# A change to a kernel

A Trainium2 kernel in raw Bass. Each change is traced through the code before it is run; then its result is given, and at the end why.

## The inputs

From the reference program:

~~~python
kernel_name = 'mk_flamingo_gated_d1_seqx_r8_5c1ed3'
~~~

The reference program's inputs, by name, type and shape:

~~~text
x: float32 [32, 128, 128]
ctx_1024: float32 [32, 128, 128]
mask_BxSxS2_bk1: bool [32, 128, 128]
g_xattn: float32 [1]
g_ffn: float32 [1]
L0_xattn_Wq: float32 [128, 128]
L0_xattn_bq: float32 [128]
L0_xattn_Wk: float32 [128, 128]
L0_xattn_bk: float32 [128]
L0_xattn_Wv: float32 [128, 128]
L0_xattn_bv: float32 [128]
L0_xattn_Wo: float32 [128, 128]
L0_xattn_bo: float32 [128]
L0_ffn_Wg: float32 [128, 8]
L0_ffn_bg: float32 [8]
L0_ffn_Wt: float32 [128, 1]
L0_ffn_bt: float32 [1]
L0_ffn_W1: float32 [8, 128, 512]
L0_ffn_b1: float32 [8, 512]
L0_ffn_W2: float32 [8, 512, 128]
L0_ffn_b2: float32 [8, 128]
~~~

## The kernel

This version passes the check below. Parts that the changes do not touch are left out, as marked.

~~~python
from contextlib import ExitStack
import concourse.bass as bass
from concourse import mybir
F32 = mybir.dt.float32
F32R = mybir.dt.float32r
BF16 = mybir.dt.bfloat16
U8 = mybir.dt.uint8
I32 = mybir.dt.int32
ALU = mybir.AluOpType
ACT = mybir.ActivationFunctionType
AX = mybir.AxisListType
P = 128
B, S, D = 32, 128, 128
H, HD = 16, 8
E, FF = 8, 512
TOK = B * S
GB = 2
GT = GB * S
NG = B // GB
SLABS, ROWS = 4, 4
# ... lines 21 to 28 left out
NGATE = E + 1
EPS = 1e-5
SCALE = float(HD) ** -0.5
# ... lines 32 to 43 stand in the diff
    n_nxt = len(order) - n_prv - n_cur
    at = present.index(what) + 1
    if cur is None and prv is None:
        return at
    if cur is None:
        return n_nxt * NG + n_cur * NG + n_prv * (NG - 1) + at
    if nxt is None:
        return n_nxt * NG + n_cur * (NG - 1) + n_prv * (NG - 2) + at
# ... lines 52 to 59 stand in the diff
    phase_b = ExitStack()
    with ctx:
        def sb(name, shape, dt, stack=ctx):
            return stack.enter_context(nc.sbuf_tensor(name, shape, dt))
        def sem(name):
            return ctx.enter_context(nc.semaphore(name))
        x_all = sb("x_all", [P, B, D], F32)
        x2_high = sb("x2_high", [P, TOK], F32R)
        x2_low = sb("x2_low", [P, TOK], F32R)
# ... lines 69 to 72 left out
        ident = sb("ident_sb", [P, P], F32)
        ident_b = sb("ident_b", [P, P], BF16)
        gates = sb("gates", [P, 2], F32)
        tanh_g = sb("tanh_g", [P, 2], F32)
        def sa(name, shape, dt):
            return sb(name, shape, dt, phase_a)
        k_masked = sa("k_masked", [P, SLABS, ROWS, GT], F32R)
        q_masked = sa("q_masked", [P, SLABS, ROWS, GT], F32R)
        k_stack = sa("k_stack", [P, SLABS, GT], F32R)
        q_stack = sa("q_stack", [P, SLABS, GT], F32R)
        k_cur = sa("k_cur", [P, SLABS, GT], F32R)
        probs = sa("probs", [P, 2, 8 * S], F32)
        v_pad = sa("v_pad", [P, GB, H, 32], F32)
        ctx_sb = sa("ctx_sb", [P, GB, D], F32)
        xn = sa("xn", [P, GB, D], F32)
        xT_high = sa("xT_high", [P, GT], F32R)
# ... lines 89 to 95 stand in the diff
        masked_ident = sa("masked_ident", [P, P], BF16)
        wqk_raw = probs[:, 0, 0:2 * SLABS * P]
        wv_raw = probs[:, 1, 0:P]
        wqk_high = sa("wqk_high", [P, 2 * SLABS * P], F32R)
        wqk_low = sa("wqk_low", [P, 2 * SLABS * P], F32R)
        wv_high = sa("wv_high", [P, P], F32R)
        wv_low = sa("wv_low", [P, P], F32R)
        wo_sb = sa("wo_sb", [P, P], F32)
        bqk = sa("bqk", [P, 2 * SLABS], F32)
        bqk_low = sa("bqk_low", [P, 2 * SLABS], F32)
        low_rows = sa("low_rows_sb", [P, 2 * SLABS], F32)
        bv_row = sa("bv_row", [P, P], F32)
        bo_row = sa("bo_row", [P, P], F32)
        bg_row = sa("bg_row", [P, NGATE], F32)
        wg_sb = sa("wg_sb", [P, NGATE], F32)
# ... lines 111 to 115 left out
        neg_max = sa("neg_max", [P, GB, H], F32)
        max_parts = sa("max_parts", [P, GB, 2 * H], F32R)
        maxT = sa("maxT", [2 * H, GT], F32R)
        headsT = sa("headsT", [P, GB, 2 * P], F32)
        sums_r = sa("sums_r", [P, GB * H], F32)
        merged = sa("merged", [P, GB * H, HD], F32)
        mergedT = sa("mergedT", [P, GT], F32)
        x_biased = sa("x_biased", [P, GB, D], F32)
# ... lines 124 to 126 left out
        x2n = sa("x2n", [P, GB, D], F32)
        x2T = sa("x2T_sb", [P, GT], F32)
        w_raw = sa("w_raw", [P, 512], F32)
        logits = sa("logits", [P, B, NGATE], F32)
# ... lines 131 to 145 left out
        weighted = sbb("weighted", [P, 2, BT], F32)
        yT = sbb("yT", [P, BT], F32)
        y_out = sbb("y_out", [P, TPB, D], F32)
# ... lines 149 to 156 stand in the diff
        ps_w = psum_b.enter_context(nc.psum_tensor("ps_w", [P, BT], F32))
        ps_t = psum_b.enter_context(nc.psum_tensor("ps_t", [P, TPB, D], F32))
        ps_y = psum_b.enter_context(nc.psum_tensor("ps_y", [P, 2, BT], F32))
        psum_b.close()
        psum_g = ExitStack()
        ps_wT = psum_g.enter_context(nc.psum_tensor("ps_wT", [P, 4, 1024], BF16))
        psum_g.close()
        x_in = sem("x_in")
        x_rest_in = sem("x_rest_in")
        waited = sem("waited")
        wts_in = sem("wts_in")
        ctx_in = sem("ctx_in")
# ... lines 169 to 171 left out
        const_pool = sem("const_pool")
# ... lines 173 to 178 left out
        ln1_done = sem("ln1_done")
        pad_done = sem("pad_done")
        xn_scaled = sem("xn_scaled")
# ... lines 182 to 189 stand in the diff
        pv_done = [sem("pv0_done"), sem("pv1_done")]
        headsT_done = sem("headsT_done")
        km_in = sem("km_in")
        kcur_in = sem("kcur_in")
        qm_in = sem("qm_in")
        max_in = sem("max_in")
        maxhigh_done = sem("maxhigh_done")
        max_done = sem("max_done")
        recip_done = sem("recip_done")
        merged_done = sem("merged_done")
        biased_done = sem("biased_done")
# ... lines 201 to 205 left out
        x2n_done = sem("x2n_done")
        x2T_done = sem("x2T_done")
        x2high_done = sem("x2high_done")
        x2low_done = sem("x2low_done")
# ... lines 210 to 231 left out
        block = ctx.enter_context(nc.Block())
        N_WTS = 14 * 16
        def settle(eng):
# ... lines 235 to 247 stand in the diff
            if not (isinstance(n, int) and n <= 0):
                eng.wait_ge(s, n)
        def fill_T(cur, b):
            return cur * (2 * GB) + (GB + b + 1)
        def fill_N(cur, b):
            return b + 1 if cur is None else cur * (2 * GB) + (2 * GB + b + 1)
        def natural_over(group):
            return group * (2 * GB) + GB
        def loop(eng, body):
# ... lines 257 to 273 left out
        def _(sp):
# ... lines 275 to 287 left out
            sp.dma_start(bo_row[:], a["bo"].partition_broadcast(P)).then_inc(wts_in, 16)
            sp.dma_start(wo_sb[:], a["woT"]).then_inc(wts_in, 16)
            sp.dma_start(wg_sb[:], a["wg"]).then_inc(wts_in, 16)
            sp.dma_start(bg_row[:], a["bg"].partition_broadcast(P)).then_inc(wts_in, 16)
# ... lines 292 to 294 left out
            sp.dma_start(x_all[:, GB:, :], a["x"][GB * S:, :].rearrange("(b p) d -> p b d", p=P)).then_inc(x_rest_in, 16)
            def body(prv, cur, nxt):
                it = (prv, cur, nxt)
# ... lines 298 to 309 stand in the diff
                        settle(sp)
                    else:
                        sp.wait_ge(pad_done, 2)
# ... lines 313 to 321 stand in the diff
                        settle(sp)
                    sp.dma_start(k_cur[:].bitcast(F32), k_stack[:].bitcast(F32)).then_inc(kcur_in, 16)
                    for r in range(ROWS):
                        rows = slice(32 * r, 32 * r + 24)
                        sp.dma_start(q_masked[rows, :, r, :].bitcast(F32), q_stack[rows, :, :].bitcast(F32)).then_inc(qm_in, 16)
                    dyn = prv is not None and not isinstance(prv, int)
                    ahead = cur + 2 if dyn else nxt + 1
                    at = bass.ds(ahead, 1) if dyn else ahead
                    misc_wait_full(sp, "ctxT", it)
                    settle(sp)
                    sp.dma_start(ctx_sb[:], ctx_v[at]).then_inc(ctx_in, 16)
# ... lines 333 to 346 left out
        def _(pool):
# ... lines 348 to 353 left out
            for n, (lo, hi) in enumerate(((0, GB), (GB, B))):
                pool.wait_ge(ln1_aggr, hi)
                nc.gpsimd.tensor_scalar(rstd[:, lo:hi], mean_var[:, lo:hi, 1], EPS, 1.0, ALU.add, ALU.mult).then_inc(ln1_pool, 1)
# ... lines 357 to 359 left out
                nc.gpsimd.tensor_tensor(shift[:, lo:hi], mean_var[:, lo:hi, 0], rstd[:, lo:hi], ALU.mult).then_inc(ln1_pool, 1)
                pool.wait_ge(ln1_pool, 4 * n + 3)
                nc.gpsimd.tensor_scalar(shift[:, lo:hi], shift[:, lo:hi], -1.0, 0.0, ALU.mult, ALU.add).then_inc(ln1_pool, 1)
                pool.wait_ge(ln1_pool, 4 * n + 4)
                if n == 0:
                    for b in range(GB):
                        nc.gpsimd.tensor_scalar(xn[:, b, :], x_all[:, b, :], rstd[:, b:b + 1], shift[:, b:b + 1],
                                                ALU.mult, ALU.add).then_inc(xn_done, 1)
                    pool.wait_ge(wts_in, N_WTS)
# ... lines 369 to 380 stand in the diff
                                                ALU.mult).then_inc(xn_scaled, 1)
                        pool.wait_ge(xn_scaled, cur + 1)
# ... lines 383 to 388 stand in the diff
                    nc.gpsimd.tensor_tensor(rstd2[:], rstd2[:], power[:, 0:GB], ALU.pow).then_inc(rstd2_done, 1)
                if nxt is not None:
                    if cur is not None:
                        pool.wait_ge(scores_full[1], natural_over(cur))
                        settle(pool)
# ... lines 394 to 403 stand in the diff
                    pool.wait_ge(wsplit_high, nxt + 1)
                    settle(pool)
                    nc.gpsimd.tensor_tensor(w_low[:, bass.ds(nxt, 1), :], w_raw[:],
                                            w_high[:, bass.ds(nxt, 1), :].bitcast(F32), ALU.subtract).then_inc(wsplit_done, 1)
                    if cur is not None:
# ... lines 409 to 414 stand in the diff
            pool.wait_ge(x2high_done, NG)
            nc.gpsimd.memset(expert_wT[:], 0.0).then_inc(wT_zeroed, 1)
            nc.gpsimd.dma_start(sel_words[:], a["sel"]).then_inc(sel_in, 16)
            pool.wait_ge(sel_in, 16)
            nc.gpsimd.tensor_copy(sel[:].rearrange("p e m -> p (e m)"), sel_words[:].bitcast(U8)).then_inc(sel_done, 1)
            def body_b(g):
                for e in range(1, E):
# ... lines 422 to 424 left out
                    nc.gpsimd.tensor_tensor(yT[:], yT[:], weighted[:, e % 2, :], ALU.add).then_inc(added, 1)
            loop_b(pool, body_b)
        @block.scalar
        def _(act):
            act.wait_ge(wts_in, N_WTS)
            nc.scalar.activation(tanh_g[:], gates[:], ACT.Tanh).then_inc(qk_w_done, 1)
            nc.scalar.activation(wqk_high[:, SLABS * P:], wqk_raw[:, SLABS * P:], ACT.Copy).then_inc(qk_w_done, 1)
            nc.scalar.activation(wqk_high[:, 0:SLABS * P], wqk_raw[:, 0:SLABS * P], ACT.Copy).then_inc(qk_w_done, 1)
            nc.scalar.activation(wv_high[:], wv_raw, ACT.Copy).then_inc(qk_w_done, 1)
            nc.scalar.activation(ident_b[:], ident[:], ACT.Copy).then_inc(const_act, 1)
            nc.scalar.activation(masked_ident[:], ident[:], ACT.Copy, scale=MASKED).then_inc(const_act, 1)
            def exp_half(cur, b, u):
                act.wait_ge(scores_full[u], fill_T(cur, b))
                wait_count(act, pv_done[u], cur * GB + b)
                nc.scalar.activation(probs[:, u, :], scores[:, 2 * u:2 * u + 2, :].rearrange("p a c -> p (a c)"),
# ... lines 440 to 476 stand in the diff
            nc.scalar.activation(g_thr[:], logits[:, :, E], ACT.Exp, scale=-1.0).then_inc(g_act, 1)
            act.wait_ge(wT_zeroed, 1)
            for q in range(4):
                act.wait_ge(g_full, q + 1)
                nc.scalar.activation(expert_wT[0:3 * E, 1024 * q:1024 * (q + 1)], ps_wT[0:3 * E, q, :], ACT.Copy).then_inc(g_copied, 1)
            wait_spare_loads(act)
            def body_b(g):
                for j in range(CH):
# ... lines 485 to 487 left out
                    nc.scalar.activation(h_sb[:, j % HBUF, :], ps_h[:, j % 4, :], ACT.Gelu_apprx_tanh,
                                         bias=b1_sb[:, j:j + 1]).then_inc(h_done, 1)
# ... lines 490 to 495 left out
        def _(dve):
            def ln1(lo, hi):
                for t in range(lo, hi):
                    nc.vector.bn_stats(stats[:, t, :], x_all[:, t, :]).then_inc(ln1_stats, 1)
                for t in range(lo, hi):
                    dve.wait_ge(ln1_stats, t + 1)
                    nc.vector.bn_aggr(mean_var[:, t, :], stats[:, t, :]).then_inc(ln1_aggr, 1)
# ... lines 503 to 505 left out
            ln1(0, GB)
            dve.wait_ge(wts_in, N_WTS)
            nc.vector.tensor_tensor(bqk_low[:], bqk[:], low_rows[:], ALU.mult).then_inc(bias_low_done, 1)
            dve.wait_ge(qk_w_done, 4)
            nc.vector.tensor_tensor(wqk_low[:], wqk_raw, wqk_high[:].bitcast(F32), ALU.subtract).then_inc(qk_w_done, 1)
            nc.vector.tensor_tensor(wv_low[:], wv_raw, wv_high[:].bitcast(F32), ALU.subtract).then_inc(qk_w_done, 1)
            def max_half(cur, b, u):
                dve.wait_ge(scores_full[u], fill_N(cur, b))
                nc.vector.tensor_reduce(neg_max[:, b, 8 * u:8 * u + 8],
                                        scores[:, 2 * u:2 * u + 2, :].rearrange("p a (r k) -> p (a r) k", k=S),
# ... lines 516 to 549 stand in the diff
                        settle(dve)
                        t = bass.ds(prv * GB + b, 1)
# ... lines 552 to 599 stand in the diff
                    settle(dve)
                    nc.vector.bn_aggr(mean_var2[:, b, :], stats2[:, b, :]).then_inc(aggr2_done, 1)
                dve.wait_ge(aggr2_done, prv * GB + GB)
                nc.vector.tensor_scalar(rstd2[:], mean_var2[:, :, 1], EPS, None, ALU.add).then_inc(var2_done, 1)
            loop(dve, body)
            steps = [0]
            def step(ins):
                steps[0] += 1
                ins.then_inc(g_dve, 1)
                dve.wait_ge(g_dve, steps[0])
            wide = [P, B, E]
# ... lines 611 to 649 left out
            def body_b(g):
                def high(j):
                    dve.wait_ge(h_done, g * CH + (j + 1))
                    wait_count(dve, w2_done, g * CH + (j - HBUF + 1))
                    V.tensor_copy(h_high[:, j % HBUF, :], h_sb[:, j % HBUF, :]).then_inc(high2_done, 1)
# ... lines 655 to 659 left out
                for j in range(CH):
                    if j + 1 < CH:
                        high(j + 1)
                    low(j)
                    if j == 2 and not (isinstance(g, int) and g == 0):
# ... lines 665 to 671 left out
        @block.tensor
        def _(pe):
# ... lines 674 to 773 stand in the diff
                    dst = scores[:, s, :].rearrange("p (r q) -> p r q", r=ROWS)
                    mm(dst, k_cur[:, s, b * S:(b + 1) * S], q_masked[:, s, :, b * S:(b + 1) * S], start=True, stop=False)
                    ins = mm(dst, mask_cur[:, b, :], masked_ident[:].unsqueeze(1).to_broadcast([P, ROWS, P]),
                             start=False, stop=True)
                ins.then_inc(scores_full[u], 1)
            def values(cur, b, k):
                pe.wait_ge(scores_read[k], fill_T(cur, b))
                if k == 0:
                    wait_count(pe, headsT_done, (cur - 1) * GB + (b + 1))
                for o in range(2):
                    for t in range(4):
                        hh = 2 * t + o
# ... lines 786 to 807 stand in the diff
            pe.wait_ge(g_dve, 20)
            for q in range(4):
                for k in range(8):
                    ins = nc.tensor.transpose(ps_wT[0:3 * E, q, k * P:(k + 1) * P], w_parts[:, 8 * q + k, :], ident_b[:])
                ins.then_inc(g_full, 1)
# ... lines 813 to 815 left out
            pe.wait_ge(x2low_done, NG)
            pe.wait_ge(x2high_done, NG)
            def second(g, j):
# ... lines 819 to 823 left out
                dst = ps_y[:, e % 2, :]
                cols = slice(f * P, (f + 1) * P)
# ... lines 826 to 828 left out
            def untranspose(g):
                pe.wait_ge(added, (g + 1) * (E - 1))
                wait_count(pe, t_read, g)
                for t in range(TPB):
                    ins = nc.tensor.transpose(ps_t[:, t, :], yT[:, t * P:(t + 1) * P], ident[:])
                ins.then_inc(t_full, 1)
            def body_b(g):
                for j in range(CH):
# ... lines 837 to 839 left out
                    cols = slice(f * P, (f + 1) * P)
# ... lines 841 to 855 left out
def kernel(**inputs):
# ... lines 857 to 860 left out
    def stack(w, axis_last):
        w = w.reshape(SLABS, ROWS, HD, axis_last)
        out = np.zeros((SLABS, ROWS, COMBOS, HD, axis_last), w.dtype)
        for c in range(3):
            out[:, :, c] = w
# ... lines 866 to 872 stand in the diff
    sel = np.zeros((P, E, P), np.uint8)
    for e in range(E):
        for j in range(3):
            sel[E * j + e, e, :] = 1
    w2 = v["L0_ffn_W2"].reshape(E, FC, P, D).transpose(0, 2, 1, 3).reshape(E, P, FC * D)
    arrays = {
        "x": v["x"].reshape(TOK, D),
        "ctx": v["ctx_1024"].reshape(TOK, D),
        "mask": v["mask_BxSxS2_bk1"].view(np.int32),
        "wqk": np.concatenate([stack(v["L0_xattn_Wq"], D).T, stack(v["L0_xattn_Wk"], D).T], 1),
        "bqk": np.concatenate([bk.reshape(SLABS, P), bq.reshape(SLABS, P)], 0).T,
# ... lines 884 to 909 left out
~~~

## The check

Each version is built for the chip and then run in the instruction-level simulator with its race detector on. The run must end, and the outputs must be finite and agree with the reference within bounds. A version can fail by a data race, a semaphore race, a deadlock, NaN or inf, wrong values, a read of memory that it has not written, or a refusal by the build. The simulator fills memory that was never written with NaN and refuses most reads of bytes that still belong to an earlier tile.

## Change 1, to the kernel above

~~~diff
--- before.py
+++ after.py
@@ -32,12 +32,16 @@
 MASKED = -(2.0 ** 126)
 MAX_THRESHOLD = 0.125
 NW = 2 * E
-BANK0 = ["xT", "p0", "p2", "p3", "p5", "p7", "heads"]
-BANK1 = ["ctxT", "p1", "max", "p4", "p6", "v", "merged", "wo", "x2T", "gate"]
+BANKS = [["max", "p23", "x2T", "gate", "merged"],
+         ["ctxT", "p01", "p67", "heads"],
+         ["xT", "p45", "v", "wo"]]
 OF_CUR = {"max", "heads", "merged", "wo"}
 OF_PRV = {"x2T", "gate"}
-def fills(order, what, it):
+def bank_of(what):
+    return [what in order for order in BANKS].index(True)
+def fills(what, it):
     prv, cur, nxt = it
+    order = BANKS[bank_of(what)]
     present = [w for w in order if (prv if w in OF_PRV else cur if w in OF_CUR else nxt) is not None]
     n_prv = sum(w in OF_PRV for w in order)
     n_cur = sum(w in OF_CUR for w in order)
@@ -52,8 +56,6 @@
     if prv is None:
         return n_nxt + at
     return cur * len(order) + (n_nxt - n_prv + at)
-def bank_of(what):
-    return 0 if what in BANK0 else 1
 def gated_block(nc, a):
     ctx = ExitStack()
     phase_a = ExitStack()
@@ -89,7 +91,7 @@
         xT_low = sa("xT_low", [P, GT], F32R)
         ctxT_high = sa("ctxT_high", [P, GT], F32R)
         ctxT_low = sa("ctxT_low", [P, GT], F32R)
-        part = sa("part", [P, 2, GT], F32R)
+        part = sa("part", [P, 4, GT], F32R)
         mask_words = sa("mask_words", [P, GB, S // 4], I32)
         mask_nxt = sa("mask_nxt", [P, GB, S], BF16)
         mask_cur = sa("mask_cur", [P, GB, S], BF16)
@@ -149,8 +151,8 @@
         phase_b.close()
         psum_a = ExitStack()
         scores = psum_a.enter_context(nc.psum_tensor("scores", [P, 4, 512], F32))
-        misc = psum_a.enter_context(nc.psum_tensor("misc", [P, 2, 512], F32))
-        heads = psum_a.enter_context(nc.psum_tensor("heads", [P, GB, 512], F32))
+        misc = psum_a.enter_context(nc.psum_tensor("misc", [P, 3, 512], F32))
+        heads = psum_a.enter_context(nc.psum_tensor("heads", [P, GB, 256], F32))
         psum_a.close()
         psum_b = ExitStack()
         ps_h = psum_b.enter_context(nc.psum_tensor("ps_h", [P, 4, BT], F32))
@@ -182,8 +184,8 @@
         xn_done = sem("xn_done")
         high_done = sem("high_done")
         part_done = sem("part_done")
-        misc_full = [sem("misc0_full"), sem("misc1_full")]
-        misc_read = [sem("misc0_read"), sem("misc1_read")]
+        misc_full = [sem("misc0_full"), sem("misc1_full"), sem("misc2_full")]
+        misc_read = [sem("misc0_read"), sem("misc1_read"), sem("misc2_read")]
         scores_full = [sem("scores0_full"), sem("scores1_full")]
         scores_read = [sem("scores0_read"), sem("scores1_read")]
         probs_done = [sem("probs0_done"), sem("probs1_done")]
@@ -235,13 +237,13 @@
             eng.sem_inc(waited, 1)
         def misc_wait_full(eng, what, it):
             k = bank_of(what)
-            eng.wait_ge(misc_full[k], fills([BANK0, BANK1][k], what, it))
+            eng.wait_ge(misc_full[k], fills(what, it))
         def misc_wait_read(eng, what, it):
             k = bank_of(what)
-            eng.wait_ge(misc_read[k], fills([BANK0, BANK1][k], what, it))
+            eng.wait_ge(misc_read[k], fills(what, it))
         def misc_wait_free(eng, what, it):
             k = bank_of(what)
-            n = fills([BANK0, BANK1][k], what, it)
+            n = fills(what, it)
             if not (isinstance(n, int) and n == 1):
                 eng.wait_ge(misc_read[k], n - 1)
         def wait_count(eng, s, n):
@@ -298,12 +300,13 @@
                 if cur is not None:
                     misc_wait_read(sp, "max", it)
                     settle(sp)
-                    for r in range(ROWS):
-                        for j in range(2):
-                            sp.dma_start(q_masked[32 * r + 24 + j:32 * r + 25 + j, :, r, :].bitcast(F32),
-                                         maxT[H * j + SLABS * r:H * j + SLABS * r + SLABS, :].bitcast(F32)).then_inc(max_in, 16)
-                if nxt is not None:
-                    misc_wait_read(sp, "p3", it)
+                    for j in range(2):
+                        sp.dma_start(q_masked[24 + j:25 + j, :, :, :].rearrange("p s r q -> p (s r) q").bitcast(F32),
+                                     maxT[H * j:H * j + H, :].bitcast(F32)).then_inc(max_in, 16)
+                if nxt is not None:
+                    misc_wait_read(sp, "p01", it)
+                    settle(sp)
+                    misc_wait_read(sp, "p23", it)
                     settle(sp)
                     if cur is not None:
                         sp.wait_ge(scores_full[1], natural_over(cur))
@@ -313,9 +316,9 @@
                     for r in range(ROWS):
                         rows = slice(32 * r, 32 * r + 32)
                         sp.dma_start(k_masked[rows, :, r, :].bitcast(F32), k_stack[rows, :, :].bitcast(F32)).then_inc(km_in, 16)
-                    misc_wait_read(sp, "p6", it)
+                    misc_wait_read(sp, "p45", it)
                     settle(sp)
-                    misc_wait_read(sp, "p7", it)
+                    misc_wait_read(sp, "p67", it)
                     settle(sp)
                     if cur is not None:
                         sp.wait_ge(scores_full[1], fill_T(cur, GB - 1))
@@ -369,12 +372,11 @@
                     pool.wait_ge(qk_w_done, 1)
                     nc.gpsimd.tensor_scalar(bo_row[:], bo_row[:], tanh_g[:, 0:1], 0.0, ALU.mult, ALU.add).then_inc(const_pool, 1)
             def body(prv, cur, nxt):
-                it = (prv, cur, nxt)
                 if nxt is not None:
                     if cur is not None:
                         last = {None: (None, None, 0), 0: (None, 0, 1)}.get(prv if prv is None or isinstance(prv, int) else "x")
-                        n = fills(BANK0, "xT", last) if last else (cur - 1) * len(BANK0) + fills(BANK0, "xT", (0, 0, 0))
-                        pool.wait_ge(misc_full[0], n)
+                        k = bank_of("xT")
+                        pool.wait_ge(misc_full[k], fills("xT", last) if last else (cur - 1) * len(BANKS[k]) + fills("xT", (0, 0, 0)))
                         settle(pool)
                         ts = bass.ds(cur * GB + GB, GB)
                         nc.gpsimd.tensor_tensor(xn[:], x_all[:, ts, :], rstd[:, ts].unsqueeze(2).to_broadcast([P, GB, D]),
@@ -383,6 +385,9 @@
                         settle(pool)
                         nc.gpsimd.tensor_tensor(xn[:], xn[:], shift[:, ts].unsqueeze(2).to_broadcast([P, GB, D]),
                                                 ALU.add).then_inc(xn_done, GB)
+                if cur is not None:
+                    nc.gpsimd.tensor_tensor(x_biased[:], x_all[:, bass.ds(cur * GB, GB), :],
+                                            bo_row[:].unsqueeze(1).to_broadcast([P, GB, D]), ALU.add).then_inc(biased_done, 1)
                 if prv is not None:
                     pool.wait_ge(var2_done, prv + 1)
                     settle(pool)
@@ -394,10 +399,6 @@
                     pool.wait_ge(mask_in, 16 * nxt + 16)
                     settle(pool)
                     nc.gpsimd.tensor_copy(mask_nxt[:], mask_words[:].bitcast(U8)).then_inc(masknxt_done, 1)
-                if cur is not None:
-                    nc.gpsimd.tensor_tensor(x_biased[:], x_all[:, bass.ds(cur * GB, GB), :],
-                                            bo_row[:].unsqueeze(1).to_broadcast([P, GB, D]), ALU.add).then_inc(biased_done, 1)
-                if nxt is not None:
                     pool.wait_ge(w_in, 16 * nxt + 16)
                     settle(pool)
                     nc.gpsimd.tensor_copy(w_high[:, bass.ds(nxt, 1), :], w_raw[:]).then_inc(wsplit_high, 1)
@@ -409,6 +410,11 @@
                         pool.wait_ge(scores_full[1], fill_T(cur, GB - 1))
                         settle(pool)
                     nc.gpsimd.tensor_copy(mask_cur[:], mask_words[:].bitcast(U8)).then_inc(maskcur_done, 1)
+                if prv is not None:
+                    pool.wait_ge(x2high_done, prv + 1)
+                    settle(pool)
+                    nc.gpsimd.tensor_tensor(x2_low[:, bass.ds(prv * GT, GT)], x2T[:],
+                                            x2_high[:, bass.ds(prv * GT, GT)].bitcast(F32), ALU.subtract).then_inc(x2low_done, 1)
             pool.wait_ge(const_pool, 5)
             loop(pool, body)
             wait_spare_loads(pool)
@@ -440,37 +446,56 @@
                                      ACT.Exp, scale=SCALE).then_inc(scores_read[u], 1)
             def body(prv, cur, nxt):
                 it = (prv, cur, nxt)
-                if nxt is not None:
-                    misc_wait_full(act, "xT", it)
-                    nc.scalar.activation(xT_high[:], misc[:, 0, 0:GT], ACT.Copy).then_inc(high_done, 1)
-                    misc_wait_full(act, "ctxT", it)
-                    nc.scalar.activation(ctxT_high[:], misc[:, 1, 0:GT], ACT.Copy).then_inc(high_done, 1)
+                def high(dst, what):
+                    misc_wait_full(act, what, it)
+                    nc.scalar.activation(dst[:], misc[:, bank_of(what), 0:GT], ACT.Copy).then_inc(high_done, 1)
+                def parts(i):
+                    what = f"p{i}{i + 1}"
+                    misc_wait_full(act, what, it)
+                    if i >= SLABS:
+                        misc_wait_read(act, f"p{i - 4}{i - 3}", it)
+                    for k in range(2):
+                        nc.scalar.activation(part[:, (i + k) % 4, :], misc[:, bank_of(what), k * GT:(k + 1) * GT], ACT.Identity,
+                                             scale=low_rows[:, i + k:i + k + 1],
+                                             bias=bqk_low[:, i + k:i + k + 1]).then_inc(part_done, 1)
+                if nxt is not None:
+                    high(ctxT_high, "ctxT")
+                if cur is not None:
+                    misc_wait_full(act, "max", it)
+                    wait_count(act, max_in, cur * 32)
+                    nc.scalar.activation(maxT[:], misc[0:2 * H, bank_of("max"), 0:GT], ACT.Copy).then_inc(misc_read[0], 1)
+                if nxt is not None:
+                    high(xT_high, "xT")
                     if cur is None:
                         act.wait_ge(bias_low_done, 1)
-                for i in range(2 * SLABS):
-                    if i == SLABS - 1 and cur is not None:
-                        misc_wait_full(act, "max", it)
-                        wait_count(act, max_in, cur * (2 * ROWS * 16))
-                        nc.scalar.activation(maxT[:], misc[0:2 * H, 1, 0:GT], ACT.Copy).then_inc(misc_read[1], 1)
-                    if nxt is not None:
-                        misc_wait_full(act, f"p{i}", it)
-                        nc.scalar.activation(part[:, i % 2, :], misc[:, bank_of(f"p{i}"), 0:GT], ACT.Identity,
-                                             scale=low_rows[:, i:i + 1], bias=bqk_low[:, i:i + 1]).then_inc(part_done, 1)
-                if cur is not None:
-                    for b in range(GB):
-                        for u in range(2):
-                            exp_half(cur, b, u)
-                    for b in range(GB):
-                        act.wait_ge(pv_done[1], cur * GB + (b + 1))
-                        nc.scalar.activation(headsT[:, b, :], heads[:, b, 0:2 * P], ACT.Copy).then_inc(headsT_done, 1)
-                    misc_wait_full(act, "merged", it)
-                    nc.scalar.activation(mergedT[:], misc[:, 1, 0:GT], ACT.Copy).then_inc(misc_read[1], 1)
+                    parts(0)
+                    parts(2)
+                if cur is not None:
+                    exp_half(cur, 0, 0)
+                if nxt is not None:
+                    parts(4)
+                if cur is not None:
+                    exp_half(cur, 0, 1)
+                if nxt is not None:
+                    parts(6)
+                if cur is not None:
+                    exp_half(cur, 1, 0)
+                    exp_half(cur, 1, 1)
                 if prv is not None:
                     misc_wait_full(act, "x2T", it)
                     wait_count(act, x2low_done, prv)
-                    nc.scalar.activation(x2T[:], misc[:, 1, 0:GT], ACT.Copy).then_inc(misc_read[1], 1)
+                    nc.scalar.activation(x2T[:], misc[:, bank_of("x2T"), 0:GT], ACT.Copy).then_inc(misc_read[0], 1)
+                if cur is not None:
+                    act.wait_ge(pv_done[1], cur * GB + 1)
+                    nc.scalar.activation(headsT[:, 0, :], heads[:, 0, :], ACT.Copy).then_inc(headsT_done, 1)
+                if prv is not None:
                     misc_wait_read(act, "x2T", it)
                     nc.scalar.activation(x2_high[:, bass.ds(prv * GT, GT)], x2T[:], ACT.Copy).then_inc(x2high_done, 1)
+                if cur is not None:
+                    act.wait_ge(pv_done[1], cur * GB + 2)
+                    nc.scalar.activation(headsT[:, 1, :], heads[:, 1, :], ACT.Copy).then_inc(headsT_done, 1)
+                    misc_wait_full(act, "merged", it)
+                    nc.scalar.activation(mergedT[:], misc[:, bank_of("merged"), 0:GT], ACT.Copy).then_inc(misc_read[0], 1)
             loop(act, body)
             act.wait_ge(g_dve, 2)
             nc.scalar.activation(g_exp[:], g_exp[:], ACT.Exp).then_inc(g_act, 1)
@@ -516,34 +541,31 @@
                                         AX.X, ALU.max, negate=True).then_inc(scores_read[u], 1)
             def body(prv, cur, nxt):
                 it = (prv, cur, nxt)
-                if nxt is not None:
-                    misc_wait_full(dve, "xT", it)
+                def stacks(i):
+                    k = bank_of(f"p{i}{i + 1}")
+                    for j in (i, i + 1):
+                        dve.wait_ge(part_done, nxt * (2 * SLABS) + (j + 1))
+                        dst = (k_stack if j < SLABS else q_stack)[:, j % SLABS, :]
+                        ins = nc.vector.scalar_tensor_tensor(dst, misc[:, k, (j - i) * GT:(j - i + 1) * GT], bqk[:, j:j + 1],
+                                                             part[:, j % 4, :].bitcast(F32), ALU.add, ALU.subtract)
+                    ins.then_inc(misc_read[k], 1)
+                if nxt is not None:
+                    misc_wait_full(dve, "ctxT", it)
                     dve.wait_ge(high_done, 2 * nxt + 1)
-                    nc.vector.tensor_tensor(xT_low[:], misc[:, 0, 0:GT], xT_high[:].bitcast(F32), ALU.subtract).then_inc(misc_read[0], 1)
+                    nc.vector.tensor_tensor(ctxT_low[:], misc[:, bank_of("ctxT"), 0:GT], ctxT_high[:].bitcast(F32), ALU.subtract).then_inc(misc_read[1], 1)
                     dve.wait_ge(high_done, 2 * nxt + 2)
-                    nc.vector.tensor_tensor(ctxT_low[:], misc[:, 1, 0:GT], ctxT_high[:].bitcast(F32), ALU.subtract).then_inc(misc_read[1], 1)
+                    nc.vector.tensor_tensor(xT_low[:], misc[:, bank_of("xT"), 0:GT], xT_high[:].bitcast(F32), ALU.subtract).then_inc(misc_read[2], 1)
                 if prv is not None:
                     for b in range(GB):
                         nc.vector.bn_stats(stats2[:, b, :], x_all[:, bass.ds(prv * GB + b, 1), :].rearrange("p b d -> p (b d)")).then_inc(stats2_done, 1)
+                    second_norm_var(prv)
                 if nxt is not None:
                     wait_count(dve, km_in, nxt * (ROWS * 16))
                     wait_count(dve, kcur_in, nxt * 16)
                     wait_count(dve, qm_in, nxt * (ROWS * 16))
-                    for i in range(2 * SLABS):
-                        dve.wait_ge(part_done, nxt * (2 * SLABS) + (i + 1))
-                        dst = (k_stack if i < SLABS else q_stack)[:, i % SLABS, :]
-                        k = bank_of(f"p{i}")
-                        nc.vector.scalar_tensor_tensor(dst, misc[:, k, 0:GT], bqk[:, i:i + 1],
-                                                       part[:, i % 2, :].bitcast(F32), ALU.add, ALU.subtract).then_inc(misc_read[k], 1)
-                        if i == SLABS - 1 and prv is not None:
-                            second_norm_var(prv)
-                elif prv is not None:
-                    second_norm_var(prv)
-                if nxt is not None:
-                    if cur is None:
-                        dve.wait_ge(x_rest_in, 16)
-                        ln1(GB, B)
-                        dve.wait_ge(const_pool, 4)
+                    stacks(0)
+                    stacks(2)
+                    stacks(4)
                 if prv is not None:
                     for b in range(GB):
                         dve.wait_ge(rstd2_done, prv + 1)
@@ -552,48 +574,49 @@
                         nc.vector.tensor_scalar(x2n[:, b, :], x_all[:, t, :].rearrange("p b d -> p (b d)"),
                                                 mean_var2[:, b, 0:1], rstd2[:, b:b + 1], ALU.subtract, ALU.mult).then_inc(x2n_done, 1)
                 if nxt is not None:
+                    stacks(6)
+                    if cur is None:
+                        dve.wait_ge(x_rest_in, 16)
+                        ln1(GB, B)
+                        dve.wait_ge(const_pool, 4)
+                if prv is not None:
+                    misc_wait_full(dve, "gate", it)
+                    nc.vector.tensor_tensor(logits[:, bass.ds(prv * GB, GB), :],
+                                            misc[:, bank_of("gate"), 0:GB * NGATE].rearrange("p (b e) -> p b e", e=NGATE),
+                                            bg_row[:].unsqueeze(1).to_broadcast([P, GB, NGATE]), ALU.add).then_inc(misc_read[0], 1)
+                if nxt is not None:
+                    max_half(cur, 0, 0)
                     misc_wait_full(dve, "v", it)
                     if cur is not None:
                         dve.wait_ge(pv_done[1], cur * GB + GB)
                     for b in range(GB):
                         dst = bass.AP(v_pad, b * H * 32, [[GB * H * 32, P], [64, H // 2], [48, 2], [1, HD]])
-                        ins = nc.vector.tensor_tensor(dst, misc[:, 1, b * D:(b + 1) * D].rearrange("p (h o d) -> p h o d", o=2, d=HD),
+                        ins = nc.vector.tensor_tensor(dst, misc[:, bank_of("v"), b * D:(b + 1) * D].rearrange("p (h o d) -> p h o d", o=2, d=HD),
                                                       bv_row[:].rearrange("p (h o d) -> p h o d", o=2, d=HD), ALU.add)
-                    ins.then_inc(misc_read[1], 1)
-                    max_half(cur, 0, 0)
+                    ins.then_inc(misc_read[2], 1)
                     max_half(cur, 0, 1)
                 if cur is not None:
                     misc_wait_full(dve, "heads", it)
-                    hv = misc[:, 0, :].rearrange("p (bh c) -> p bh c", c=16)
+                    hv = misc[:, bank_of("heads"), :].rearrange("p (bh c) -> p bh c", c=16)
                     nc.vector.reciprocal(sums_r[:].unsqueeze(2), hv[:, :, 8:9]).then_inc(recip_done, 1)
                     dve.wait_ge(recip_done, cur + 1)
                     nc.vector.tensor_tensor(merged[:], hv[:, :, 0:HD], sums_r[:].unsqueeze(2).to_broadcast([P, GB * H, HD]),
-                                            ALU.mult).then_inc(misc_read[0], 1)
+                                            ALU.mult).then_inc(misc_read[1], 1)
                 if nxt is not None:
                     max_half(cur, 1, 0)
                 if cur is not None:
                     misc_wait_full(dve, "wo", it)
                     dve.wait_ge(biased_done, cur + 1)
                     nc.vector.scalar_tensor_tensor(x_all[:, bass.ds(cur * GB, GB), :].rearrange("p b d -> p (b d)"),
-                                                   misc[:, 1, 0:GT], tanh_g[:, 0:1], x_biased[:].rearrange("p b d -> p (b d)"),
-                                                   ALU.mult, ALU.add).then_inc(misc_read[1], 1)
+                                                   misc[:, bank_of("wo"), 0:GT], tanh_g[:, 0:1], x_biased[:].rearrange("p b d -> p (b d)"),
+                                                   ALU.mult, ALU.add).then_inc(misc_read[2], 1)
                 if nxt is not None:
                     max_half(cur, 1, 1)
-                    src = neg_max[:].rearrange("p b (s r) -> p b s r", r=ROWS)
-                    mp = max_parts[:].rearrange("p b (j r s) -> p b j s r", j=2, r=ROWS)
                     for u in range(2):
                         dve.wait_ge(scores_read[u], fill_N(cur, GB - 1))
-                    nc.vector.tensor_copy(mp[:, :, 0], src).then_inc(maxhigh_done, 1)
+                    nc.vector.tensor_copy(max_parts[:, :, 0:H], neg_max[:]).then_inc(maxhigh_done, 1)
                     dve.wait_ge(maxhigh_done, nxt + 1)
-                    nc.vector.tensor_tensor(mp[:, :, 1], src, mp[:, :, 0].bitcast(F32), ALU.subtract).then_inc(max_done, 1)
-                if prv is not None:
-                    dve.wait_ge(x2high_done, prv + 1)
-                    nc.vector.tensor_tensor(x2_low[:, bass.ds(prv * GT, GT)], x2T[:],
-                                            x2_high[:, bass.ds(prv * GT, GT)].bitcast(F32), ALU.subtract).then_inc(x2low_done, 1)
-                    misc_wait_full(dve, "gate", it)
-                    nc.vector.tensor_tensor(logits[:, bass.ds(prv * GB, GB), :],
-                                            misc[:, 1, 0:GB * NGATE].rearrange("p (b e) -> p b e", e=NGATE),
-                                            bg_row[:].unsqueeze(1).to_broadcast([P, GB, NGATE]), ALU.add).then_inc(misc_read[1], 1)
+                    nc.vector.tensor_tensor(max_parts[:, :, H:2 * H], neg_max[:], max_parts[:, :, 0:H].bitcast(F32), ALU.subtract).then_inc(max_done, 1)
             def second_norm_var(prv):
                 for b in range(GB):
                     dve.wait_ge(stats2_done, prv * GB + (b + 1))
@@ -674,100 +697,102 @@
             mm = nc.tensor.matmul
             def body(prv, cur, nxt):
                 it = (prv, cur, nxt)
-                if nxt is not None:
+                def turn(what, src, rows=P):
+                    k = bank_of(what)
+                    misc_wait_free(pe, what, it)
+                    for b in range(GB):
+                        ins = nc.tensor.transpose(misc[0:rows, k, b * S:(b + 1) * S], src(b), ident[:])
+                    ins.then_inc(misc_full[k], 1)
+                def project(i):
+                    what = f"p{i}{i + 1}"
+                    k = bank_of(what)
+                    misc_wait_free(pe, what, it)
+                    src_h, src_l = (ctxT_high, ctxT_low) if i < SLABS else (xT_high, xT_low)
+                    for j in (i, i + 1):
+                        at = (j + SLABS) % (2 * SLABS) * P
+                        cols = slice(at, at + P)
+                        dst = misc[:, k, (j - i) * GT:(j - i + 1) * GT]
+                        mm(dst, wqk_high[:, cols], src_h[:], start=True, stop=False)
+                        mm(dst, wqk_high[:, cols], src_l[:], start=False, stop=False)
+                        ins = mm(dst, wqk_low[:, cols], src_h[:], start=False, stop=True)
+                    ins.then_inc(misc_full[k], 1)
+                if nxt is not None:
+                    pe.wait_ge(ctx_in, nxt * 16 + 16)
+                    turn("ctxT", lambda b: ctx_sb[:, b, :])
                     pe.wait_ge(xn_done, nxt * GB + GB)
-                    misc_wait_free(pe, "xT", it)
-                    for b in range(GB):
-                        ins = nc.tensor.transpose(misc[:, 0, b * S:(b + 1) * S], xn[:, b, :], ident[:])
-                    ins.then_inc(misc_full[0], 1)
-                    pe.wait_ge(ctx_in, nxt * 16 + 16)
-                    misc_wait_free(pe, "ctxT", it)
-                    for b in range(GB):
-                        ins = nc.tensor.transpose(misc[:, 1, b * S:(b + 1) * S], ctx_sb[:, b, :], ident[:])
-                    ins.then_inc(misc_full[1], 1)
+                    turn("xT", lambda b: xn[:, b, :])
                     if cur is None:
                         pe.wait_ge(qk_w_done, 6)
-                for i in range(2 * SLABS):
-                    if i == SLABS - 1 and cur is not None:
-                        pe.wait_ge(max_done, cur + 1)
-                        misc_wait_free(pe, "max", it)
-                        for b in range(GB):
-                            ins = nc.tensor.transpose(misc[0:2 * H, 1, b * S:(b + 1) * S], max_parts[:, b, :].bitcast(F32), ident[:])
-                        ins.then_inc(misc_full[1], 1)
-                    if nxt is not None:
-                        if i == 0:
-                            misc_wait_read(pe, "ctxT", it)
-                        if i == SLABS:
-                            misc_wait_read(pe, "xT", it)
-                        misc_wait_free(pe, f"p{i}", it)
-                        src_h, src_l = (ctxT_high, ctxT_low) if i < SLABS else (xT_high, xT_low)
-                        cols = slice(((i + SLABS) % (2 * SLABS)) * P, ((i + SLABS) % (2 * SLABS) + 1) * P)
-                        k = bank_of(f"p{i}")
-                        dst = misc[:, k, 0:GT]
-                        mm(dst, wqk_high[:, cols], src_h[:], start=True, stop=False)
-                        mm(dst, wqk_high[:, cols], src_l[:], start=False, stop=False)
-                        mm(dst, wqk_low[:, cols], src_h[:], start=False, stop=True).then_inc(misc_full[k], 1)
+                if cur is not None:
+                    pe.wait_ge(max_done, cur + 1)
+                    turn("max", lambda b: max_parts[:, b, :].bitcast(F32), 2 * H)
+                if nxt is not None:
+                    misc_wait_read(pe, "ctxT", it)
+                    project(0)
+                    project(2)
+                    misc_wait_read(pe, "xT", it)
+                    project(4)
                 if cur is not None:
                     pe.wait_ge(kcur_in, cur * 16 + 16)
                     pe.wait_ge(qm_in, cur * (ROWS * 16) + ROWS * 16)
-                    pe.wait_ge(max_in, cur * (2 * ROWS * 16) + 2 * ROWS * 16)
+                    pe.wait_ge(max_in, cur * 32 + 32)
                     pe.wait_ge(maskcur_done, cur + 1)
                     transposed(cur, 0, 0)
                     transposed(cur, 0, 1)
+                if nxt is not None:
+                    project(6)
+                if cur is not None:
                     transposed(cur, 1, 0)
                     values(cur, 0, 0)
                     transposed(cur, 1, 1)
                     values(cur, 0, 1)
+                if prv is not None:
+                    pe.wait_ge(x2n_done, prv * GB + GB)
+                    turn("x2T", lambda b: x2n[:, b, :])
                 if nxt is not None:
                     misc_wait_free(pe, "v", it)
                     for b in range(GB):
-                        dst = misc[:, 1, b * D:(b + 1) * D]
+                        dst = misc[:, bank_of("v"), b * D:(b + 1) * D]
                         h_, l_ = ctxT_high[:, b * S:(b + 1) * S], ctxT_low[:, b * S:(b + 1) * S]
                         mm(dst, h_, wv_high[:], start=True, stop=False)
                         mm(dst, l_, wv_high[:], start=False, stop=False)
                         ins = mm(dst, h_, wv_low[:], start=False, stop=True)
-                    ins.then_inc(misc_full[1], 1)
+                    ins.then_inc(misc_full[2], 1)
                 if cur is not None:
                     values(cur, 1, 0)
+                if nxt is not None:
+                    natural(it, 0, 0)
+                if cur is not None:
                     values(cur, 1, 1)
-                if nxt is not None:
-                    natural(it, 0)
-                if cur is not None:
-                    pe.wait_ge(headsT_done, cur * GB + GB)
+                if prv is not None:
+                    misc_wait_read(pe, "x2T", it)
+                    misc_wait_free(pe, "gate", it)
+                    for b in range(GB):
+                        ins = mm(misc[:, bank_of("gate"), b * NGATE:(b + 1) * NGATE], x2T[:, b * S:(b + 1) * S], wg_sb[:], start=True, stop=True)
+                    ins.then_inc(misc_full[0], 1)
+                if nxt is not None:
+                    natural(it, 0, 1)
+                if cur is not None:
                     misc_wait_free(pe, "heads", it)
                     for b in range(GB):
+                        pe.wait_ge(headsT_done, cur * GB + (b + 1))
                         for k in range(2):
-                            ins = nc.tensor.transpose(misc[:, 0, (2 * b + k) * P:(2 * b + k + 1) * P],
+                            ins = nc.tensor.transpose(misc[:, bank_of("heads"), (2 * b + k) * P:(2 * b + k + 1) * P],
                                                       headsT[:, b, k * P:(k + 1) * P], ident[:])
-                    ins.then_inc(misc_full[0], 1)
+                    ins.then_inc(misc_full[1], 1)
                 if nxt is not None:
                     natural(it, 1, 0)
                 if cur is not None:
                     misc_wait_read(pe, "heads", it)
-                    misc_wait_free(pe, "merged", it)
-                    for b in range(GB):
-                        ins = nc.tensor.transpose(misc[:, 1, b * S:(b + 1) * S],
-                                                  merged[:, b * H:(b + 1) * H, :].rearrange("p h d -> p (h d)"), ident[:])
-                    ins.then_inc(misc_full[1], 1)
+                    turn("merged", lambda b: merged[:, b * H:(b + 1) * H, :].rearrange("p h d -> p (h d)"))
                 if nxt is not None:
                     natural(it, 1, 1)
                 if cur is not None:
                     misc_wait_read(pe, "merged", it)
                     misc_wait_free(pe, "wo", it)
                     for b in range(GB):
-                        ins = mm(misc[:, 1, b * D:(b + 1) * D], mergedT[:, b * S:(b + 1) * S], wo_sb[:], start=True, stop=True)
-                    ins.then_inc(misc_full[1], 1)
-                if prv is not None:
-                    pe.wait_ge(x2n_done, prv * GB + GB)
-                    misc_wait_free(pe, "x2T", it)
-                    for b in range(GB):
-                        ins = nc.tensor.transpose(misc[:, 1, b * S:(b + 1) * S], x2n[:, b, :], ident[:])
-                    ins.then_inc(misc_full[1], 1)
-                    misc_wait_read(pe, "x2T", it)
-                    misc_wait_free(pe, "gate", it)
-                    for b in range(GB):
-                        ins = mm(misc[:, 1, b * NGATE:(b + 1) * NGATE], x2T[:, b * S:(b + 1) * S], wg_sb[:], start=True, stop=True)
-                    ins.then_inc(misc_full[1], 1)
+                        ins = mm(misc[:, bank_of("wo"), b * D:(b + 1) * D], mergedT[:, b * S:(b + 1) * S], wo_sb[:], start=True, stop=True)
+                    ins.then_inc(misc_full[2], 1)
             def transposed(cur, b, u):
                 pe.wait_ge(scores_read[u], fill_T(cur, b) - 1)
                 for s in (2 * u, 2 * u + 1):
@@ -786,22 +811,19 @@
                         ins = mm(heads[32 * t:32 * t + 32, b, k * P:(k + 1) * P], v_pad[:, b, 8 * k + hh, :],
                                  probs[:, k, hh * S:(hh + 1) * S], start=(o == 0), stop=(o == 1))
                 ins.then_inc(pv_done[k], 1)
-            def natural(it, b, half=None):
+            def natural(it, b, u):
                 prv, cur, nxt = it
-                if b == 0:
+                if b == 0 and u == 0:
                     pe.wait_ge(km_in, nxt * (ROWS * 16) + ROWS * 16)
-                    misc_wait_read(pe, "p7", it)
-                    misc_wait_read(pe, "p6", it)
+                    misc_wait_read(pe, "p45", it)
+                    misc_wait_read(pe, "p67", it)
                     pe.wait_ge(masknxt_done, nxt + 1)
-                for s in range(SLABS) if half is None else (2 * half, 2 * half + 1):
-                    u = s // 2
-                    if s % 2 == 0:
-                        wait_count(pe, scores_read[u], fill_N(cur, b) - 1)
+                wait_count(pe, scores_read[u], fill_N(cur, b) - 1)
+                for s in (2 * u, 2 * u + 1):
                     dst = scores[:, s, :].rearrange("p (r k) -> p r k", r=ROWS)
                     mm(dst, q_stack[:, s, b * S:(b + 1) * S], k_masked[:, s, :, b * S:(b + 1) * S], start=True, stop=False)
                     ins = mm(dst, masked_ident[:], mask_nxt[:, b, :].unsqueeze(1).to_broadcast([P, ROWS, S]), start=False, stop=True)
-                    if s % 2:
-                        ins.then_inc(scores_full[u], 1)
+                ins.then_inc(scores_full[u], 1)
             pe.wait_ge(wts_in, N_WTS)
             pe.wait_ge(const_act, 2)
             loop(pe, body)
@@ -866,7 +888,7 @@
         return out.reshape(SLABS * P, axis_last)
     bq = stack(v["L0_xattn_bq"].reshape(D, 1), 1).reshape(SLABS, ROWS, COMBOS, HD)
     bk = stack(v["L0_xattn_bk"].reshape(D, 1), 1).reshape(SLABS, ROWS, COMBOS, HD)
-    bk[:, :, 3, 0:2] = 1.0
+    bk[:, 0, 3, 0:2] = 1.0
     low = np.zeros((2, SLABS, ROWS, COMBOS, HD), np.float32)
     low[0, :, :, 1] = 1.0
     low[1, :, :, 2] = 1.0
~~~

### Trace

1. The hunks, in the diff's order.
 - `BANKS` and `fills`: three misc orders, with pairs p01, p23, p45 and p67.
 - `part` goes from 2 to 4 slots of GT (GT=256), which adds 2 KiB per partition.
 - PSUM: `misc` has 3 banks, and `heads` is [P,2,256] F32.
 - `misc_full` and `misc_read` have three semaphores each.
 - SP: two max DMAs replace eight, into partitions 24 and 25. The p waits are renamed, and one on p01 is added.
 - Pool: `x_biased` moves ahead of the `var2_done` wait. `x2_low` moves here from DVE.
 - ACT: `high`, `parts`, interleaved `exp_half`, an earlier x2T, and headsT per b.
 - DVE: `stacks` pairs, an earlier `logits`, a plain head order in `max_parts`.
 - PE: a new order with `turn` and `project`; `natural` per half.
 - Host: `bk[:, 0, 3, 0:2]`.

2. PSUM size. scores takes 4 banks, misc 3, and heads 2*256*4 = 2048 bytes, which is 1. The total is 8, so it fits. `part` adds 2048 bytes of SBUF; the total cannot be formed from the printed lines.

3. Do the PE fills follow `BANKS`? PE issues ctxT, xT, max, p01, p23, p45, p67, x2T, v, gate, heads, merged, wo. Bank 0 sees max, p23, x2T, gate, merged. Bank 1 sees ctxT, p01, p67, heads. Bank 2 sees xT, p45, v, wo. All three match. For a full trip, bank 0 has n_nxt=1, n_prv=2, n_cur=2. At cur=1, the first trip gives 1 fill and the second 3, so the base is 4; the formula gives 1*5+1-2 = 4. The counts agree.

4. Does the max rearrangement keep the values? `neg_max` is indexed 8u+(a r) = 4s+r. The destination "p (s r) q" lists 4s+r too, and `max_parts` holds high in 0:H and low in H:2H. `k_stack` now holds ones only at partitions 24 and 25, which meet `q_masked[24+j, s, r]` for every r. The q DMA for r=0 writes rows 0..23 and leaves 24 and 25 alone. Two DMAs give 32, matching `cur * 32` on ACT and `cur * 32 + 32` on PE. Values hold.

5. Can the new order deadlock? On a middle trip, PE `project(4)` needs xT read by DVE, which needs `high(xT_high, "xT")`, which follows max on ACT. `transposed(cur,0,0)` needs max_in, which SP starts after ACT has read max. ACT `parts(4)` waits for p01 to be read, which `stacks(0)` does before anything later. `stacks(6)` needs `parts(6)`, after `exp_half(cur,0,1)`, which needs only `transposed(cur,0,1)`, issued before `project(6)`. x2n needs `rstd2_done`, whose Pool step waits only on `var2_done`, issued before the stacks. No cycle is found in the printed lines.

6. `x_biased` on Pool. The old place was after `pool.wait_ge(var2_done, prv + 1)`. The new place is directly after the xn add, before that wait. What orders its overwrite after the previous read?
 - The reader is DVE's wo step, `scalar_tensor_tensor(... x_biased[:] ...)`, which increments `misc_read[2]`.
 - Trip (None,0,1): Pool writes `x_biased` for cur=0 and raises `biased_done` to 1. DVE reads it late in the trip, after heads, `max_half(cur, 1, 0)` and the fill of wo.
 - Trip (0,1,2): Pool waits `misc_full[2]` at `fills("xT", (None, 0, 1))`. Bank 2 has n_nxt=3 (xT, p45, v) and n_cur=1. The prv-None branch gives 3+1 = 4, the xT fill of trip (None,0,1). That fill comes near the start of that trip, before its wo.
 - Pool then waits `xn_scaled`, its own increment, adds shift into xn, and writes `x_biased` for cur=1.

7. Could an earlier Pool wait cover it? In trip (None,0,1) Pool's last waits are `mask_in`, `w_in`, `wsplit_high`, `scores_full[1]` at `natural_over(0)` = 2, and `fill_T(0,1)`. The last is `transposed(cur,1,1)` on PE, issued before v, heads, merged and wo. With prv None, neither the `var2_done` nor the `x2high_done` branch runs. None of these follows DVE's wo of that trip, so nothing orders the read of `x_biased` for cur=0 before the write for cur=1. Under the old place, `var2_done` of 1 came from `second_norm_var(0)`, queued on DVE after that wo; that wait now stands after the write.

8. Does a middle trip close it? In trip (i-2,i-1,i), Pool's xT wait counts the fill of trip i-1. Its PE predecessor in bank 2 is the wo of trip i-2, so that covers only the read two trips back. The new tail wait `x2high_done, prv + 1` from trip i-1 is met by ACT's x2_high, which ACT issues before merged and hence before wo of trip i-1. The overwrite stays unordered on every middle trip. It is a write-after-read race between Pool and DVE, and new values there would also spoil the residual.

9. `heads` now shares one bank. ACT reads `heads[:, 0, :]` after `pv_done[1]` reaches cur*2+1. PE's `values(cur,1,0)` waits `scores_read[0]` at fill_T(cur,1) and `headsT_done` at (cur-1)*2+2, which is the previous trip's. `values(cur,1,1)` waits only for `scores_read[1]`. So PE may write columns 256..511 of the bank while ACT reads 0..255, on the same quadrants. The Trainium skill's PSUM page says two engines on one bank and quadrant collide even at disjoint columns. This is a second unordered pair of the same class. Accumulation itself holds, since each quadrant's start/stop pair closes before the next start there.

10. `parts` and `stacks`. DVE reads column half 0 of a pair after one `part_done` while ACT may be reading half 1 of the same bank. By the same page, reads against reads collide as well. Whether the detector counts such a pair is not shown.

11. `part[:, j % 4]`: reuse at i=4 is guarded by `misc_wait_read(act, "p01", it)`, and at i=6 by p23. At i=0 of the next trip, ACT's wait on p01 full follows the ctxT fill, which needs last trip's heads read, which needs p67 read. Slots 0 and 1, last used by p45, were read earlier on DVE, so those slots are covered. `x2_low` on Pool waits `x2high_done`, and ACT's next x2T waits `x2low_done` at prv. Those close.

12. Ranking. The `x_biased` overwrite lacks any ordering from the third trip on, whatever the timing; the bank sharing of step 9 is first possible in the trip before. Both are unordered accesses to memory. The forecast is that the race detector stops this version.

Verdict before the run: it fails with a data race (chance of passing: 5 in 100).

### Result

The version failed with a data race.

~~~text
PsumBankConflict: PSUM bank conflict (core 0): DVE READ(misc) and the earlier Activation READ(misc) both use PSUM bank 5, partitions 0-31, and nothing orders them: the earlier instruction is Activation instruction #10 and engine DVE is only synchronized with Activation instructions through #9.
Prior Instruction I-571 : ACT Activation out=[dt.float32r@part_set+256:[[1024, 128], [1, 256]]] in=[dt.float32@misc_set+768:[[1536, 128], [1, 256]], dt.float32@bqk_low_set+1:[[8, 128], [1, 1]], dt.float32@low_rows_sb_set+1:[[8, 128], [1, 1]], 0] func=ActivationFunctionType.Identity  update:S[part_done]++1
Current Instruction I-1272 : DVE TensorScalarPtr wait:S[part_done]>=1 out=[dt.float32r@k_stack_set:[[1024, 128], [1, 256]]] in=[dt.float32@misc_set+512:[[1536, 128], [1, 256]], dt.float32@bqk_set:[[8, 128], [1, 1]], dt.float32@part_set:[[1024, 128], [1, 256]]] op0=AluOpType.add reverse0=False op1=AluOpType.subtract reverse1=False apply_transpose=False is_tensor_scalar_addr=False is_scalar_tensor_tensor=True is_tensor_tensor_scan=False negate_second_output=False 
~~~

## Trying a fix

Step 10 names the reported pair: with `part_done` at 1, I-1272 reads `misc_set+512` in bank 5 beside I-571 at `+768`; `(j + 1)` must become `(i + 2)`. Steps 6 to 9 add `x_biased` and `heads`. DVE's last `bn_stats` also directly follows the `wo` write of `x_all`; it needs `misc_read`.

~~~diff
--- before.py
+++ after.py
@@ -386,11 +386,11 @@
                         nc.gpsimd.tensor_tensor(xn[:], xn[:], shift[:, ts].unsqueeze(2).to_broadcast([P, GB, D]),
                                                 ALU.add).then_inc(xn_done, GB)
-                if cur is not None:
-                    nc.gpsimd.tensor_tensor(x_biased[:], x_all[:, bass.ds(cur * GB, GB), :],
-                                            bo_row[:].unsqueeze(1).to_broadcast([P, GB, D]), ALU.add).then_inc(biased_done, 1)
                 if prv is not None:
                     pool.wait_ge(var2_done, prv + 1)
                     settle(pool)
                     nc.gpsimd.tensor_tensor(rstd2[:], rstd2[:], power[:, 0:GB], ALU.pow).then_inc(rstd2_done, 1)
+                if cur is not None:
+                    nc.gpsimd.tensor_tensor(x_biased[:], x_all[:, bass.ds(cur * GB, GB), :],
+                                            bo_row[:].unsqueeze(1).to_broadcast([P, GB, D]), ALU.add).then_inc(biased_done, 1)
                 if nxt is not None:
                     if cur is not None:
@@ -545,5 +545,5 @@
                     k = bank_of(f"p{i}{i + 1}")
                     for j in (i, i + 1):
-                        dve.wait_ge(part_done, nxt * (2 * SLABS) + (j + 1))
+                        dve.wait_ge(part_done, nxt * (2 * SLABS) + (i + 2))
                         dst = (k_stack if j < SLABS else q_stack)[:, j % SLABS, :]
                         ins = nc.vector.scalar_tensor_tensor(dst, misc[:, k, (j - i) * GT:(j - i + 1) * GT], bqk[:, j:j + 1],
@@ -557,4 +557,6 @@
                     nc.vector.tensor_tensor(xT_low[:], misc[:, bank_of("xT"), 0:GT], xT_high[:].bitcast(F32), ALU.subtract).then_inc(misc_read[2], 1)
                 if prv is not None:
+                    if cur is None:
+                        dve.wait_ge(misc_read[bank_of("wo")], NG * len(BANKS[bank_of("wo")]))
                     for b in range(GB):
                         nc.vector.bn_stats(stats2[:, b, :], x_all[:, bass.ds(prv * GB + b, 1), :].rearrange("p b d -> p (b d)")).then_inc(stats2_done, 1)
@@ -805,5 +807,5 @@
                 pe.wait_ge(scores_read[k], fill_T(cur, b))
                 if k == 0:
-                    wait_count(pe, headsT_done, (cur - 1) * GB + (b + 1))
+                    wait_count(pe, headsT_done, cur * GB + b)
                 for o in range(2):
                     for t in range(4):
~~~

Both parts of a pair are read before DVE touches the bank. The `headsT_done` counts `cur * GB` and `cur * GB + 1` keep PE out while ACT reads `heads`; ACT's copy needs only fills issued earlier, so no cycle appears. `x_biased` follows `var2_done`, which follows the previous `wo`. The last wait equals all 4 * NG reads of bank 2. An ordering slip in left-out lines remains the main risk. Chance of passing: 77 in 100.

The patched version passed the check.

The pass confirms the four hunks together; none was tested alone, and the patched version was not run on a chip. It gives up DVE's first read beside ACT's second, part of the `heads` overlap and the hoist of `x_biased` over the `var2_done` wait. That `bn_stats` "directly follows" the `wo` write guesses at the left-out `loop`, so its wait is unproven. "needs only fills issued earlier" is false: ACT's queue also waits for Pool at `x2low_done`.

## Why change 1 failed

The rule, from the PSUM skill page and the message: two engines must be ordered per bank and quadrant, reads against reads included, whatever the columns.

Before the change, each fill held one projection with one ACT read, and the same wait covered it. ACT's next read of that bank needed a refill behind DVE's `misc_read`.

On a chip the page reports ScalarE-read with VectorE-read raising `PSUM_COLLISION` and returning wrong data when they coincide in time; this kernel was not run on one.

The trace in hindsight. Step 10 described the reported pair exactly, but left open "Whether the detector counts such a pair"; the result settles that it does. Step 12 ranks "The `x_biased` overwrite" first, yet step 10's pair already occurs in the first trip, while `x_biased` is overwritten without order only from the third.

Steps 6-8 and 9 name further unordered pairs by the printed code; no run reported either. The patched version has neither: Pool writes `x_biased` after its `var2_done` wait, and `values` waits `headsT_done` at `cur * GB + b`.

Step 5's "needs only" overlooks that `exp_half(cur, 0, 1)` also waits `pv_done[1]` at `cur * GB`; the previous trip meets that count, so no cycle follows. Step 7's claim about `mask_in` and `w_in` rests on left-out issue lines.

To carry over. When a change packs two results into one PSUM bank, check that the consumer is ordered against each of the other engine's accesses to the same bank and quadrants, not just to its own columns. Two reads by different engines count too.
